# A change to a kernel

A Trainium2 kernel in raw Bass. Each change is traced through the code before it is run; then its result is given, and at the end why.

## The inputs

The reference program's inputs, by name, type and shape:

~~~text
x: float32 [8, 256, 128]
ctx_1024: float32 [8, 512, 128]
g_xattn: float32 [1]
g_ffn: float32 [1]
L0_xattn_ln_gamma: float32 [128]
L0_xattn_ln_beta: float32 [128]
L0_xattn_w_q: float32 [128, 1024]
L0_xattn_w_kv: float32 [128, 2048]
L0_xattn_w_out: float32 [1024, 128]
L0_xattn_b_out: float32 [128]
L0_xattn_gate: float32 [1]
L0_ffn_gate_w: float32 [128, 8]
L0_ffn_w1: float32 [8, 128, 512]
L0_ffn_w2: float32 [8, 512, 128]
~~~

## The kernel

This version passes the check below. Parts that the changes do not touch are left out, as marked.

~~~python
from contextlib import ExitStack
import concourse.bass as bass
from concourse import mybir
F32 = mybir.dt.float32
F32R = mybir.dt.float32r
F16 = mybir.dt.float16
BF16 = mybir.dt.bfloat16
U32 = mybir.dt.uint32
ALU = mybir.AluOpType
ACT = mybir.ActivationFunctionType
AX = mybir.AxisListType
P = 128
def gated_block(nc, x, ctx_1024, g_xattn, g_ffn, ln_gamma, ln_beta, w_q, w_kv, w_out, b_out, gate,
                gate_w, w1, w2, out):
    B, SQ, D = x.shape
    SK = ctx_1024.shape[1]
    INNER = w_q.shape[1]
    DH = 64
    H = INNER // DH
    PAIRS = H // 2
    QT = SQ // P
    KT = SK // P
    TT = B * QT
    E, _, F = w1.shape
    FT = F // P
    CAP = 160
    SLOTS = E * CAP
    ST_TILES = SLOTS // P
    SCALE = float(DH) ** -0.5
    EPS = 1e-5
    KQ = SK + SQ
    H_KHI, H_QHI, H_KLO, H_QLO = 0, SK, KQ, KQ + SK
    HLW = 2 * KQ
    LIFT = 7.0
    AHEAD = 2
    DROPPED = 4096.0
    ROW = 2 * D + 2
    R_X, R_ID, R_PROB = D, 2 * D, 2 * D + 1
    table = nc.dram_tensor("experts_table", (SLOTS, ROW), F32).ap()
    with ExitStack() as ctx:
        def sb(name, shape, dt):
            return ctx.enter_context(nc.sbuf_tensor(name, shape, dt))
        def pb(name, shape, dt=F32):
            return ctx.enter_context(nc.psum_tensor(name, shape, dt))
        def sem(name):
            return ctx.enter_context(nc.semaphore(name))
# ... lines 47 to 53 left out
        w_lo = sb("w_lo", [P, 3 * INNER], F32R)
# ... lines 55 to 60 left out
        HL = sb("HL", [P, 2, HLW], F32R)
        VH = sb("VH", [P, KT, H, DH + 2], F16)
        VL = sb("VL", [P, KT, H, DH], F16)
        P32 = sb("P32", [P, 2, QT, 2 * SK], F32)
        PARTS = sb("PARTS", [P, 2, QT, 2, 2 * SK], F16)
        PT = sb("PT", [P, 2, QT, 2, 2, KT, P], F16)
        parts32 = PARTS[:].rearrange("p a q s n -> p (a q s n)").bitcast(F32)
        wraw = sb("wraw", [P, 3 * INNER], F32)
        MXL = sb("MXL", [P, 2, QT, 2, 2], F32)
        NB = sb("NB", [P, 2, QT, 2], F32)
        rden = sb("rden", [P, 2, 2 * QT], F32)
        O = sb("O", [P, QT, INNER], F32)
        OT = sb("OT", [P, QT * PAIRS, P], F32)
# ... lines 74 to 104 left out
        XN = sb("XN", [P, QT, D], F32)
        XS = sb("XS", [P, SQ], F32)
# ... lines 107 to 148 left out
        w_hi_done = sem("w_hi_done")
        w_lo_done = sem("w_lo_done")
        w_lo_rest_done = sem("w_lo_rest_done")
        xt_psum = sem("xt_psum")
        xt_f32 = sem("xt_f32")
# ... lines 154 to 159 left out
        kq_hi_done = sem("kq_hi_done")
        kq_lo_done = sem("kq_lo_done")
        max_done = sem("max_done")
        bias_done = sem("bias_done")
# ... lines 164 to 208 left out
        def slots(b):
            for hp in range(PAIRS):
                yield b * PAIRS + hp, hp
        def back(b, hp, k):
            return (b, hp - k) if hp >= k else (b - 1, hp - k + PAIRS)
        def is_last(b):
            return isinstance(b, int) and b == B - 1
        def is_first(b):
            return isinstance(b, int) and b == 0
        def each_batch(body):
            for b in range(B):
                body(b)
        def v_group(b, hp):
            if hp >= PAIRS - 2:
                return None if is_last(b) else (b + 1, 0, hp - PAIRS + 2)
            return (b, 0, hp + 2) if hp < 2 else (b, 1, hp - 2)
        OT_STEPS = {4: (0, 0), 6: (0, 1), 0: (1, 2), 2: (1, 3)}
        def ot_group(b, hp):
            if hp not in OT_STEPS or (is_first(b) and OT_STEPS[hp][0]):
                return None
            return (b - OT_STEPS[hp][0], OT_STEPS[hp][1])
        def transposed_value(j):
            return 16 * (j // 2 + 1)
        PROJECT_STEP = 3
        CTX_STEP = 1
        VALUES_BEHIND = 2
        def next_pair(b, hp, k):
            return (b, hp + k) if hp + k < PAIRS else (b + 1, hp + k - PAIRS)
        HALF = INNER // 2
        W_PARTS = [(c, half) for half in range(2) for c in (1, 0, 2)]
        def w_cols(part):
            c, half = W_PARTS[part]
            return slice(c * INNER + half * HALF, c * INNER + (half + 1) * HALF)
        X_STATS_STEP, XN_STEP, X_STEP = 0, 2, 3
        def x_tiles(b):
            return range(b * QT, b * QT + QT)
        def x_bank(b):
            return psEF[:, 768:768 + SQ] if b else psO
        def kq_bank(j):
            return psCD if j == 1 else psEF
        def score_bank(qt):
            return psCD if qt else psAB
        V_BANKS = [psX, psO]
        psV = psEF[:, 0:512]
        FFN_BANKS = [psAB[:, 0:512], psCD[:, 0:512]]
        psEF2 = psEF[:].rearrange("p (i n) -> p i n", i=2)
        STORE_STEP, TOKT_STEP, LOGITS_STEP, RANKS_STEP = 4, 5, 6, 7
        BO_STEP, BIAS_STEP = 2, 3
        ROUTE = 14
        FULL = float(E * CAP - 1)
        OUT_GROUPS = ST_TILES // 2
        ROWS_AFTER = [-(-2 * P * (i + 1) // CAP) - 1 for i in range(OUT_GROUPS)]
        ROWS_BEFORE = [-(-(e + 1) * CAP // (4 * P)) for e in range(E)]
        LATE_ROWS = 3
        block = ctx.enter_context(nc.Block())
        @block.sync
        def _(sp):
            def load_w(part):
                c, half = W_PARTS[part]
                cols = slice(half * HALF, (half + 1) * HALF)
                src = w_q[:, cols] if c == 0 else w_kv[:, (c - 1) * INNER + half * HALF:(c - 1) * INNER + (half + 1) * HALF]
                sp.dma_start(wraw[:, w_cols(part)], src).then_inc(w_in[part], 16)
            sp.dma_start(X1[:, 0:QT, :], x_t[:, 0:QT, :]).then_inc(x_in, 16)
# ... lines 272 to 281 left out
            def x1_store(b):
                sp.wait_ge(x1_done, B - 1 + QT if is_last(b) else b + 1)
                sp.dma_start(out_b[b], x_now).then_inc(x1_out, 16)
            sp.dma_start(bo[:], b_out.rearrange("(o n) -> o n", o=1).to_broadcast([P, D])).then_inc(bo_in, 16)
# ... lines 286 to 290 left out
            def transpose_parts(j, qt):
                par = j % 2
                sp.wait_ge(plo_done, 2 * j + qt + 1)
                if j >= 2 and qt == 0:
                    sp.wait_ge(pv_done, j - 1)
                sp.dma_start_transpose(PT[:, par, qt].rearrange("p s h k n -> p (s h k) n"),
                                       PARTS[:, par, qt].rearrange("p s n -> p (s n)")).then_inc(pt_in[qt][par], 16)
            def batch(b):
                for j, hp in slots(b):
                    if hp == 0 and b == 1:
                        for e in range(E):
                            sp.dma_start(w2s[:, e], w2[e].rearrange("(c p) d -> p c d", p=P)).then_inc(w2_in, 16)
                    if is_first(b) and hp:
                        sp.dma_start(w1s[:, hp, :], w1[hp]).then_inc(exp_w_in, 16)
                    if hp == CTX_STEP + 1 and b + 2 < B:
                        sp.wait_ge(ctxt_psum, b + 2)
                        sp.dma_start(ctx_raw[:], ctx_t[b + 2]).then_inc(ctx_in, 16)
                    for qt in range(QT):
                        transpose_parts(j, qt)
                    if hp == STORE_STEP and not is_first(b):
                        x1_store(b - 1)
            each_batch(batch)
            x1_store(B - 1)
            sp.wait_ge(scattered, 32 + 16 * TT)
            for i in range(3):
                tiles = slice(4 * i, min(4 * i + 4, ST_TILES))
                sp.dma_start(xe[:, tiles, :], table.rearrange("(t p) d -> p t d", p=P)[:, tiles, :]).then_inc(xe_in[i], 16)
            sp.wait_ge(x1_out, 16 * B)
            sp.wait_ge(out_done, 16 * ST_TILES)
        @block.gpsimd
        def _(pool):
# ... lines 322 to 328 left out
            def x_rstd(b):
                ts = slice(b * QT, b * QT + QT)
                if b == 0:
                    pool.wait_ge(xvv_done, 1)
                else:
                    pool.wait_ge(xmv_done, b * QT + QT)
                    pool.tensor_scalar(vv[:, ts], mv[:, ts, 1], 1.0 + EPS, EPS * EPS, ALU.mult, ALU.add).then_inc(xvv_done, 1)
                    pool.wait_ge(xvv_done, b + 1)
                pool.tensor_tensor(rstd[:, ts], vv[:, ts], mhalf[:, ts], ALU.pow).then_inc(xrstd_done, 1)
            def xn(b):
                pool.wait_ge(xrstd_done, b + 1)
                pool.wait_ge(xt_psum, b)
                for q, t in enumerate(x_tiles(b)):
                    pool.tensor_scalar(XN[:, q, :], X1[:, t, :], mv[:, t, 0:1], rstd[:, t:t + 1], ALU.subtract,
                                       ALU.mult).then_inc(xn_done, 1)
            def xt_lo(b):
                pool.wait_ge(xt_hi_done, b + 1)
                pool.tensor_tensor(xT_lo[:, b % 2, :], XS[:], xT_hi[:, b % 2, :].bitcast(F32),
                                   ALU.subtract).then_inc(xt_lo_done, 1)
# ... lines 348 to 363 left out
            for part in range(3, 6):
                cs = w_cols(part)
                pool.wait_ge(w_hi_done, part + 1)
                pool.tensor_tensor(w_lo[:, cs], wraw[:, cs], w_hi[:, cs].bitcast(F32), ALU.subtract)\
                    .then_inc(w_lo_rest_done, 1)
            pool.wait_ge(zeros_done, 1)
            for i in range(2):
# ... lines 371 to 373 left out
            def token_rstd(b):
                if is_last(b):
                    pool.wait_ge(vv_done, b + 1)
                else:
                    pool.wait_ge(mv_done, b * QT + QT)
                    pool.tensor_scalar(vv[:, 0:QT], mv[:, 0:QT, 1], EPS, None, ALU.add).then_inc(vv_done, 1)
                    pool.wait_ge(vv_done, b + 1)
                pool.tensor_tensor(rstd[:, 0:QT], vv[:, 0:QT], mhalf[:, 0:QT], ALU.pow).then_inc(rstd_done, 1)
            def tokens(b):
                pool.wait_ge(rstd_done, b + 1)
                for q in range(QT):
                    pool.tensor_scalar(tok[:, q, :], x_now[:, q, :], mv[:, q, 0:1], rstd[:, q:q + 1], ALU.subtract,
                                       ALU.mult).then_inc(tok_done, 1)
            def mark_first(b):
                pool.wait_ge(route, b * ROUTE + 5)
                for t in range(QT):
                    pool.tensor_scalar(hot[:, t, :], iota_e[:, t, :], place3[:, t, 1:2], None, ALU.is_equal)\
                        .then_inc(hot_done, 1)
            def scatter(b):
                pool.wait_ge(slot_done, b + 1)
                pool.wait_ge(scattered, 32 + b * 16 * QT)
                pool.wait_ge(x1_out, 16 * b + 16)
                pool.tensor_copy(row[:, :, R_ID], ids[:, b * QT:b * QT + QT]).then_inc(id_done, 1)
                pool.wait_ge(id_done, b + 1)
                for t in range(QT):
                    pool.indirect_dma_start(out=table, out_offset=bass.IndirectOffsetOnAxis(slot_now[:, t:t + 1], 0),
                                            in_=row[:, t, :], in_offset=None, bounds_check=SLOTS - 1,
                                            oob_is_err=False).then_inc(scattered, 16)
            def batch(b):
                for j, hp in slots(b):
                    if hp == X_STATS_STEP + 1 and not is_last(b):
                        x_rstd(b + 1)
                    if hp == XN_STEP and not is_last(b):
                        xn(b + 1)
                    if hp == BIAS_STEP:
                        pool.wait_ge(bo_scaled, 1)
                        i = b * QT
                        pool.tensor_tensor(X1[:, i:i + QT, :], X1[:, i:i + QT, :],
                                           bo[:].unsqueeze(1).to_broadcast([P, QT, D]), ALU.add).then_inc(x_biased, 1)
                    if hp == PROJECT_STEP + 1 and not is_first(b):
                        token_rstd(b - 1)
                        tokens(b - 1)
                    if hp == X_STEP + 2 and not is_last(b):
                        xt_lo(b + 1)
                    if hp == 0 and b > 1:
                        scatter(b - 2)
                    for qt in range(QT):
                        par = hp % 2
                        pool.wait_ge(phi_done[qt], j + 1)
                        if j >= 2:
                            pool.wait_ge(pt_in[qt][par], transposed_value(j - 2))
                        pool.tensor_tensor(PARTS[:, par, qt, 1], P32[:, par, qt], PARTS[:, par, qt, 0],
                                           ALU.subtract).then_inc(plo_done, 1)
                    if hp == LOGITS_STEP and not is_first(b):
                        mark_first(b - 1)
            each_batch(batch)
# ... lines 430 to 441 left out
        def _(act):
            def split_w(part):
                cs = w_cols(part)
                act.wait_ge(w_in[part], 16)
                act.activation(w_hi[:, cs], wraw[:, cs], ACT.Copy).then_inc(w_hi_done, 1)
            def xt_hi(b):
                act.wait_ge(xt_psum, b + 1)
                if b:
                    act.wait_ge(xt_lo_done, b)
                act.activation(XS[:], x_bank(b)[:, 0:SQ], ACT.Identity, bias=norm_q[:, 1:2],
                               scale=norm_q[:, 0:1]).then_inc(xt_f32, 1)
                act.wait_ge(xt_f32, b + 1)
                act.activation(xT_hi[:, b % 2, :], XS[:], ACT.Copy).then_inc(xt_hi_done, 1)
            def ctxt_hi(b):
                act.wait_ge(ctxt_psum, b + 1)
                act.activation(cT_hi[:, b % 2, :], psX[:], ACT.Copy).then_inc(ctxt_hi_done, 1)
            def kq_hi(b, hp):
                j = b * PAIRS + hp
                act.wait_ge(kq_psum, j + 1)
                act.activation(HL[:, hp % 2, H_KHI:H_KHI + KQ], kq_bank(j)[:, 0:KQ], ACT.Copy).then_inc(kq_hi_done, 1)
            def v_hi(b, half, kt, bank=psV):
                n = b * 2 * KT + half * KT + kt
                act.wait_ge(v_psum, n + 1)
                act.activation(VH[:, kt, 8 * half:8 * half + 8, 0:DH],
                               bank[:].rearrange("p (h d) -> p h d", d=DH), ACT.Copy).then_inc(v_hi_done, 1)
            def tokt_copy(b, bank=psX):
                act.wait_ge(tokt_psum, b + 1)
                act.activation(tT[:], bank[:, 0:QT * P], ACT.Copy).then_inc(tokt_done, 1)
            def router_exp(b):
                act.wait_ge(route, b * ROUTE + 2)
                act.activation(lexp[:], cand[:], ACT.Exp).then_inc(lexp_done, 1)
            def ot_copy(b, i, bank=psX):
                act.wait_ge(ot_psum, b * 4 + i + 1)
                if i < 2 and not is_first(b):
                    act.wait_ge(proj_psum, b)
                act.activation(OT[:, 4 * i:4 * i + 4, :], bank[:].rearrange("p (t c) -> p t c", c=P),
                               ACT.Copy).then_inc(ot_done, 1)
            def exps(b, hp, qt):
                j = b * PAIRS + hp
                par = hp % 2
                act.wait_ge(bias_done, 2 * j + qt + 1)
                if j >= 2:
                    act.wait_ge(plo_done, 2 * j - 4 + qt + 1)
                for h in range(2):
                    last = act.activation(P32[:, par, qt, SK * h:SK * h + SK], score_bank(qt)[:, SK * h:SK * h + SK],
                                          ACT.Exp, bias=NB[:, par, qt, h:h + 1])
                last.then_inc(exp_done, 1)
            def phi_second(b, hp):
                j = b * PAIRS + hp
                act.wait_ge(exp_done, 2 * j + 2)
                if j >= 2:
                    act.wait_ge(pt_in[1][hp % 2], transposed_value(j - 2))
                act.activation(PARTS[:, hp % 2, 1, 0], P32[:, hp % 2, 1], ACT.Copy).then_inc(phi_done[1], 1)
            split_w(0)
            ctxt_hi(0)
            act.wait_ge(small_in, 32)
            act.activation(norm_q[:], norm_in[:], ACT.Copy, scale=SCALE).then_inc(norm_scaled, 1)
            act.wait_ge(norm_scaled, 1)
            xt_hi(0)
            split_w(1)
            split_w(2)
            kq_hi(0, 0)
            kq_hi(0, 1)
            for part in range(3, 6):
                split_w(part)
            v_hi(0, 0, 0, V_BANKS[0])
            v_hi(0, 0, 1, V_BANKS[1])
            act.wait_ge(tgates_in, 48)
            act.activation(tgates[:], gates[:], ACT.Tanh).then_inc(tgate_done, 1)
            def batch(b):
                for j, hp in slots(b):
                    if not (is_last(b) and hp + AHEAD >= PAIRS):
                        kq_hi(*next_pair(b, hp, AHEAD))
                    exps(b, hp, 0)
                    exps(b, hp, 1)
                    if ot_group(b, hp):
                        ot_copy(*ot_group(b, hp))
                    if hp == CTX_STEP and not is_last(b):
                        ctxt_hi(b + 1)
                    if hp == TOKT_STEP and not is_first(b):
                        tokt_copy(b - 1)
                    if v_group(b, hp):
                        v_hi(*v_group(b, hp))
                    phi_second(b, hp)
                    if hp == X_STEP and not is_last(b):
                        xt_hi(b + 1)
                    if hp == LOGITS_STEP and not is_first(b):
                        router_exp(b - 1)
            each_batch(batch)
            ot_copy(B - 1, 2, psEF[:, 512:1024])
            ot_copy(B - 1, 3, FFN_BANKS[0])
            tokt_copy(B - 1, FFN_BANKS[1])
            router_exp(B - 1)
            def rows_in(i):
                n = min(4, ST_TILES - 4 * i)
                act.wait_ge(xet_psum, i + 1)
                act.activation(xeT[:, 512 * i:512 * i + n * P], FFN_BANKS[i % 2][:, 0:n * P], ACT.Copy).then_inc(xet_done, 1)
            rows_in(0)
            rows_in(1)
            for e in range(E):
                if e == LATE_ROWS:
                    rows_in(2)
                for i in range(2):
                    act.wait_ge(h_psum, 2 * e + i + 1)
                    if e >= 2:
                        act.wait_ge(y_psum, e - 1)
                    act.activation(hT[:, e % 2, 2 * i:2 * i + 2, :],
                                   psEF2[:, i, 0:2 * CAP].rearrange("p (f c) -> p f c", f=2), ACT.Relu).then_inc(h_done, 1)
        @block.vector
        def _(dve):
            def x_moments(b):
                for t in x_tiles(b):
                    dve.bn_stats(stats[:, t, :], X1[:, t, :]).then_inc(xstats_done, 1)
                for t in x_tiles(b):
                    dve.wait_ge(xstats_done, t + 1)
                    dve.bn_aggr(mv[:, t, :], stats[:, t, :]).then_inc(xmv_done, 1)
                dve.wait_ge(xmv_done, b * QT + QT)
                ts = slice(b * QT, b * QT + QT)
                if b == 0:
                    dve.tensor_scalar(vv[:, ts], mv[:, ts, 1], 1.0 + EPS, EPS * EPS, ALU.mult, ALU.add)\
                       .then_inc(xvv_done, 1)
            def split_w(part):
                cs = w_cols(part)
                dve.wait_ge(w_hi_done, part + 1)
                dve.tensor_tensor(w_lo[:, cs], wraw[:, cs], w_hi[:, cs].bitcast(F32), ALU.subtract).then_inc(w_lo_done, 1)
            def xn(b):
                dve.wait_ge(xrstd_done, b + 1)
                for q, t in enumerate(x_tiles(b)):
                    dve.tensor_scalar(XN[:, q, :], X1[:, t, :], mv[:, t, 0:1], rstd[:, t:t + 1], ALU.subtract,
                                      ALU.mult).then_inc(xn_done, 1)
            def xt_lo(b):
                dve.wait_ge(xt_hi_done, b + 1)
                dve.tensor_tensor(xT_lo[:, b % 2, :], XS[:], xT_hi[:, b % 2, :].bitcast(F32),
                                  ALU.subtract).then_inc(xt_lo_done, 1)
            def ctxt_lo(b):
                dve.wait_ge(ctxt_hi_done, b + 1)
                dve.tensor_tensor(cT_lo[:, b % 2, :], psX[:], cT_hi[:, b % 2, :].bitcast(F32), ALU.subtract).then_inc(ctxt_lo_done, 1)
            def kq_lo(b, hp):
                j = b * PAIRS + hp
                dve.wait_ge(kq_hi_done, j + 1)
                hl = HL[:, hp % 2, :]
                dve.tensor_tensor(hl[:, H_KLO:H_KLO + KQ], kq_bank(j)[:, 0:KQ],
                                  hl[:, H_KHI:H_KHI + KQ].bitcast(F32), ALU.subtract).then_inc(kq_lo_done, 1)
            def v_lo(b, half, kt, bank=psV):
                n = b * 2 * KT + half * KT + kt
                dve.wait_ge(v_hi_done, n + 1)
                dve.tensor_tensor(VL[:, kt, 8 * half:8 * half + 8, :], bank[:].rearrange("p (h d) -> p h d", d=DH),
                                  VH[:, kt, 8 * half:8 * half + 8, 0:DH], ALU.subtract).then_inc(v_lo_done, 1)
            def row_max(b, hp, qt):
                j = b * PAIRS + hp
                par = hp % 2
                dve.wait_ge(score_psum, 2 * j + qt + 1)
                dve.tensor_reduce(MXL[:, par, qt, :, 0], score_bank(qt)[:].rearrange("p (h n) -> p h n", h=2), AX.X, ALU.max,
                                  negate=True).then_inc(max_done, 1)
                dve.wait_ge(max_done, 2 * j + qt + 1)
                dve.tensor_reduce(NB[:, par, qt, :], MXL[:, par, qt], AX.X, ALU.add).then_inc(bias_done, 1)
            def phi_first(b, hp):
                j = b * PAIRS + hp
                dve.wait_ge(exp_done, 2 * j + 1)
                if j >= 2:
                    dve.wait_ge(pt_in[0][hp % 2], transposed_value(j - 2))
                dve.tensor_copy(PARTS[:, hp % 2, 0, 0], P32[:, hp % 2, 0]).then_inc(phi_done[0], 1)
            def normalise_heads(b, hp):
                j = b * PAIRS + hp
                sums = psO[:, 0:2 * QT * (DH + 1)].rearrange("p (g d) -> p g d", d=DH + 1)
                dve.wait_ge(pv_done, j + 1)
                dve.reciprocal(rden[:, hp % 2, :], sums[:, :, DH]).then_inc(rden_done, 1)
                dve.wait_ge(rden_done, j + 1)
                if hp % 2 == 0 and not is_first(b):
                    dve.wait_ge(ot_psum, b * 4 - 4 + hp // 2 + 1)
                o = O[:, :, P * hp:P * hp + P].rearrange("p q (h d) -> p h q d", h=2)
                dve.tensor_tensor(o, sums[:, :, 0:DH].rearrange("p (h q) d -> p h q d", h=2),
                                  rden[:, hp % 2, :].rearrange("p (h q) -> p h q", h=2).unsqueeze(3)
                                  .to_broadcast([P, 2, QT, DH]), ALU.mult).then_inc(norm_done, 1)
            def add_attention(b, banks=None):
                dve.wait_ge(proj_psum, b + 1)
                dve.wait_ge(x_biased, b + 1)
                dve.wait_ge(scattered, 32 + b * 16 * QT)
                if banks:
                    for q, bank in enumerate(banks):
                        dve.scalar_tensor_tensor(out=x_now[:, q, :], in0=bank[:, 0:D], scalar=gscale[:, 0:1],
                                                 in1=X1[:, b * QT + q, :], op0=ALU.mult, op1=ALU.add).then_inc(x1_done, 1)
                    return
                dve.scalar_tensor_tensor(out=x_now, in0=psX[:, 0:QT * D].rearrange("p (q d) -> p q d", q=QT),
                                         scalar=gscale[:, 0:1], in1=X1[:, bass.ds(b * QT, QT), :], op0=ALU.mult,
                                         op1=ALU.add).then_inc(x1_done, 1)
            def token_moments(b):
                dve.wait_ge(x1_done, B - 1 + QT if is_last(b) else b + 1)
                dve.tensor_copy(mark[:], gscale[:])
                for q in range(QT):
                    dve.bn_stats(stats[:, q, :], x_now[:, q, :]).then_inc(stats_done, 1)
                dve.wait_ge(stats_done, b * QT + QT)
                dve.tensor_copy(mark[:], gscale[:])
                for q in range(QT):
                    dve.bn_aggr(mv[:, q, :], stats[:, q, :]).then_inc(mv_done, 1)
                dve.wait_ge(mv_done, b * QT + QT)
                if is_last(b):
                    dve.tensor_scalar(vv[:, 0:QT], mv[:, 0:QT, 1], EPS, None, ALU.add).then_inc(vv_done, 1)
            def tokens(b):
                dve.wait_ge(rstd_done, b + 1)
                for q in range(QT):
                    dve.tensor_scalar(tok[:, q, :], x_now[:, q, :], mv[:, q, 0:1], rstd[:, q:q + 1], ALU.subtract,
                                      ALU.mult).then_inc(tok_done, 1)
            def wide(a):
                return a.unsqueeze(2).to_broadcast([P, QT, E])
            def choose(b):
                n = b * ROUTE
                lg = ps_logits.rearrange("p (t e) -> p t e", e=E)
                dve.wait_ge(logit_psum, b + 1)
                dve.tensor_reduce(lmax[:], lg, AX.X, ALU.max).then_inc(route, 1)
                dve.wait_ge(route, n + 1)
                dve.tensor_tensor(cand[:], lg, wide(lmax[:]), ALU.subtract).then_inc(route, 1)
                for t in range(QT):
                    dve.scalar_tensor_tensor(out=winners[:, t, :], in0=lg[:, t, :], scalar=lmax[:, t:t + 1],
                                             in1=iota_e[:, t, :], op0=ALU.is_equal, op1=ALU.mult).then_inc(route, 1)
                dve.wait_ge(route, n + 4)
                dve.tensor_reduce(place3[:, :, 1], winners[:], AX.X, ALU.min).then_inc(route, 1)
            def place(b):
                n = b * ROUTE
                ranks = ps_ranks.rearrange("p (t e) -> p t e", e=E)
                dve.wait_ge(pos_psum, b + 1)
                dve.tensor_tensor(rank_hot[:], ranks[:, 0:QT, :], hot, ALU.mult).then_inc(route, 1)
                dve.tensor_copy(taken[:], ranks[:, QT, :]).then_inc(route, 1)
                dve.wait_ge(lexp_done, b + 1)
                dve.tensor_reduce(lsum[:], lexp[:], AX.X, ALU.add).then_inc(route, 1)
                dve.wait_ge(route, n + 6)
                dve.tensor_reduce(place3[:, :, 0], rank_hot[:], AX.X, ALU.add).then_inc(route, 1)
                dve.wait_ge(route, n + 8)
                dve.reciprocal(prob1[:], lsum[:]).then_inc(route, 1)
                dve.wait_ge(route, n + 9)
                for t in range(QT):
                    dve.tensor_scalar(place3[:, t, 2:3], place3[:, t, 0:1], FULL + CAP, DROPPED, ALU.is_gt, ALU.mult)\
                       .then_inc(route, 1)
                dve.wait_ge(route, n + 10)
                for t in range(QT):
                    dve.tensor_scalar(row[:, t, R_PROB:R_PROB + 1], prob1[:, t:t + 1], tgates[:, 2:3], None, ALU.mult)\
                       .then_inc(route, 1)
                dve.wait_ge(route, n + 14)
                with nc.allow_low_precision(reason="whole numbers below 8192"):
                    dve.tensor_reduce(slot_now[:], place3[:], AX.X, ALU.add).then_inc(slot_done, 1)
            dve.wait_ge(x_in, 16)
            x_moments(0)
            xn(0)
            split_w(0)
            ctxt_lo(0)
            xt_lo(0)
            split_w(1)
            split_w(2)
            kq_lo(0, 0)
            kq_lo(0, 1)
            dve.wait_ge(pool_consts, 2)
            for kt in range(2):
                v_lo(0, 0, kt, V_BANKS[kt])
            def batch(b):
                for j, hp in slots(b):
                    row_max(b, hp, 0)
                    row_max(b, hp, 1)
                    if not (is_last(b) and hp + AHEAD >= PAIRS):
                        kq_lo(*next_pair(b, hp, AHEAD))
                    if hp == PROJECT_STEP and not is_first(b):
                        phi_first(b, hp)
                        add_attention(b - 1)
                        token_moments(b - 1)
                        normalise_heads(*back(b, hp, VALUES_BEHIND))
                    else:
                        if j >= VALUES_BEHIND:
                            normalise_heads(*back(b, hp, VALUES_BEHIND))
                        phi_first(b, hp)
                    if hp == X_STATS_STEP and not is_last(b):
                        if is_first(b):
                            dve.wait_ge(x_rest_in, 16)
                        x_moments(b + 1)
                    if hp == CTX_STEP and not is_last(b):
                        ctxt_lo(b + 1)
                    if v_group(b, hp):
                        v_lo(*v_group(b, hp))
                    if hp == LOGITS_STEP and not is_first(b):
                        choose(b - 1)
                    if hp == RANKS_STEP and not is_first(b):
                        place(b - 1)
                    if is_first(b) and hp == BO_STEP:
                        dve.wait_ge(tgate_done, 1)
                        dve.tensor_tensor(gscale[:], tgates[:, 0:1], tgates[:, 1:2], ALU.mult).then_inc(gscale_done, 1)
                        dve.wait_ge(gscale_done, 1)
                        dve.wait_ge(bo_in, 16)
                        dve.tensor_scalar(bo[:], bo[:], gscale[:, 0:1], None, ALU.mult).then_inc(bo_scaled, 1)
                        dve.wait_ge(ident_zero, 4)
                        dve.wait_ge(pool_consts, 5)
            each_batch(batch)
            normalise_heads(B - 1, PAIRS - 2)
            normalise_heads(B - 1, PAIRS - 1)
            add_attention(B - 1, [psX, psEF[:, 0:512]])
            token_moments(B - 1)
            tokens(B - 1)
            choose(B - 1)
            place(B - 1)
            for i in range(3):
                dve.wait_ge(xe_in[i], 16)
            dve.tensor_scalar(empty[:], xe[:, :, R_ID], 0.0, DROPPED, ALU.is_equal, ALU.mult).then_inc(target_done, 1)
            dve.wait_ge(target_done, 1)
            dve.scalar_tensor_tensor(out=target[:], in0=xe[:, :, R_ID], scalar=-1.0, in1=empty[:], op0=ALU.add,
                                     op1=ALU.add).then_inc(target_done, 1)
            def y_rows(i):
                dve.wait_ge(yrow_psum, i + 1)
                for n in range(2):
                    t = 2 * i + n
                    dve.scalar_tensor_tensor(out=yrows[:, t, :], in0=FFN_BANKS[i % 2][:, P * n:P * n + P],
                                             scalar=xe[:, t, R_PROB:R_PROB + 1], in1=xe[:, t, R_X:R_X + D],
                                             op0=ALU.mult, op1=ALU.add).then_inc(final_done, 1)
            for e in range(E):
                dve.wait_ge(y_psum, e + 1)
                dve.tensor_copy(yT[:, e * CAP:(e + 1) * CAP], [psO, psX][e % 2][:, 0:CAP]).then_inc(y_done, 1)
                for i in range(OUT_GROUPS):
                    if ROWS_AFTER[i] == e:
                        y_rows(i)
        @block.tensor
        def _(pe):
            def matmul3(dst, hi_l, lo_l, hi_r, lo_r):
                pe.matmul(dst, hi_l, hi_r, start=True, stop=False)
                pe.matmul(dst, hi_l, lo_r, start=False, stop=False)
                return pe.matmul(dst, lo_l, hi_r, start=False, stop=True)
            x_free = [None]
            ef_free = []
            def wait_x(free_when):
                if x_free[0]:
                    pe.wait_ge(*x_free[0])
                x_free[0] = free_when
            def ctx_transposes(b):
                pe.wait_ge(ctx_in, 16 * b + 16)
                wait_x((ctxt_lo_done, b + 1))
                for kt in range(KT):
                    last = pe.transpose(psX[:, P * kt:P * kt + P], ctx_raw[:, kt, :], ident[:])
                last.then_inc(ctxt_psum, 1)
            def k_project(b, hp):
                j = b * PAIRS + hp
                if j == AHEAD:
                    pe.wait_ge(kq_lo_done, 1)
                elif j > AHEAD:
                    pe.wait_ge(kq_lo_done, j)
                    for free_when in ef_free:
                        pe.wait_ge(*free_when)
                    ef_free.clear()
                pe.wait_ge(ctxt_lo_done, b + 1)
                k_cols = slice(INNER + P * hp, INNER + P * hp + P)
                matmul3(kq_bank(j)[:, 0:SK], w_hi[:, k_cols], w_lo[:, k_cols], cT_hi[:, b % 2, :], cT_lo[:, b % 2, :])
            def q_project(b, hp):
                q_cols = slice(P * hp, P * hp + P)
                if hp == 0:
                    pe.wait_ge(xt_lo_done, b + 1)
                matmul3(kq_bank(b * PAIRS + hp)[:, SK:KQ], w_hi[:, q_cols], w_lo[:, q_cols], xT_hi[:, b % 2, :],
                        xT_lo[:, b % 2, :])\
                    .then_inc(kq_psum, 1)
            def v_project(b, half, kt, bank=psV, behind=None):
                v_free = (v_lo_done, b * 2 * KT + half * KT + kt + 1)
                if behind is not None:
                    pe.wait_ge(kq_lo_done, min(behind + 1, B * PAIRS))
                    ef_free.append(v_free)
                elif bank is psX:
                    wait_x(v_free)
                else:
                    pe.wait_ge(xt_f32, 1)
                pe.wait_ge(ctxt_lo_done, b + 1)
                cs = slice(P * kt, P * kt + P)
                ws = slice(2 * INNER + 512 * half, 2 * INNER + 512 * half + 512)
                matmul3(bank[:], cT_hi[:, b % 2, cs], cT_lo[:, b % 2, cs], w_hi[:, ws], w_lo[:, ws]).then_inc(v_psum, 1)
            def scores(b, hp, qt):
                j = b * PAIRS + hp
                hl = HL[:, hp % 2, :]
                if qt == 0:
                    pe.wait_ge(kq_lo_done, j + 1)
                elif j == 0:
                    pe.wait_ge(kq_lo_done, 2)
                if j:
                    pe.wait_ge(exp_done, 2 * j - 2 + qt + 1)
                for k, q in ((H_KHI, H_QHI), (H_KLO, H_QHI), (H_KHI, H_QLO)):
                    for h in range(2):
                        rows = slice(64 * h, 64 * h + 64)
                        last = pe.matmul(score_bank(qt)[:, SK * h:SK * h + SK], hl[rows, q + P * qt:q + P * qt + P],
                                         hl[rows, k:k + SK], start=(q == H_QHI and k == H_KHI), stop=(q == H_QLO))
                last.then_inc(score_psum, 1)
            def values(b, hp):
                j = b * PAIRS + hp
                par = hp % 2
                if j:
                    pe.wait_ge(norm_done, j)
                else:
                    pe.wait_ge(row_consts, 1)
                if hp % 4 == 0:
                    pe.wait_ge(v_lo_done, b * 2 * KT + KT * (hp // 4 + 1))
                for qt in range(QT):
                    pe.wait_ge(pt_in[qt][par], transposed_value(j))
                    for h in range(2):
                        head = 2 * hp + h
                        g = (h * QT + qt) * (DH + 1)
                        for kt in range(KT):
                            phi, plo = PT[:, par, qt, 0, h, kt, :], PT[:, par, qt, 1, h, kt, :]
                            first_, last_ = kt == 0, kt == KT - 1
                            pe.matmul(psO[:, g:g + DH + 1], phi, VH[:, kt, head, 0:DH + 1], start=first_, stop=False)
                            pe.matmul(psO[:, g:g + DH], phi, VL[:, kt, head, :], start=False, stop=False)
                            last = pe.matmul(psO[:, g:g + DH + 1], plo, VH[:, kt, head, 0:DH + 1], start=False,
                                             stop=last_)
                last.then_inc(pv_done, 1)
            def o_transposes(b, i, bank=psX):
                if bank is psX:
                    wait_x((ot_done, b * 4 + i + 1))
                pe.wait_ge(norm_done, b * PAIRS + 2 * i + 2)
                for n in range(4):
                    pair, qt = divmod(4 * i + n, QT)
                    last = pe.transpose(bank[:, P * n:P * n + P], O[:, qt, P * pair:P * pair + P], ident[:])
                last.then_inc(ot_psum, 1)
            def tok_transposes(b, bank=psX):
                if bank is psX:
                    wait_x((tokt_done, b + 1))
                pe.wait_ge(tok_done, b * QT + QT)
                for q in range(QT):
                    last = pe.transpose(bank[:, P * q:P * q + P], tok[:, q, :], ident[:])
                last.then_inc(tokt_psum, 1)
            def logits(b, behind=None):
                if behind is not None:
                    pe.wait_ge(kq_lo_done, behind + 1)
                    ef_free.append((route, b * ROUTE + 4))
                pe.wait_ge(tokt_done, b + 1)
                pe.wait_ge(exp_w_in, 16 + 16 * E)
                for q in range(QT):
                    last = pe.matmul(ps_logits[:, E * q:E * q + E], tT[:, P * q:P * q + P], gw[:], start=True, stop=True)
                last.then_inc(logit_psum, 1)
            def ranks(b):
                if not is_last(b):
                    wait_x((route, b * ROUTE + 7))
                pe.wait_ge(hot_done, QT * (b + 1))
                if b:
                    pe.wait_ge(route, (b - 1) * ROUTE + 7)
                else:
                    pe.wait_ge(pool_consts, 5)
                carried = taken[:].unsqueeze(1).to_broadcast([P, QT + 1, E])
                pe.matmul(ps_ranks.rearrange("p (t e) -> p t e", e=E), ident[:], carried, start=True, stop=False)
                for i, (counts, c) in enumerate(((tri, 2), (ones_bf, 1), (ones_bf, 0))):
                    last = pe.matmul(ps_ranks, counts[:], hot_padded[:, c:c + QT + 1, :].rearrange("p t e -> p (t e)"),
                                     start=False, stop=(i == 2))
                last.then_inc(pos_psum, 1)
            def project_last(b, pairs):
                if not pairs[0]:
                    pe.wait_ge(*x_free[0])
                pe.wait_ge(ot_done, b * 4 + (pairs[-1] + 1) // 2)
                for qt in range(QT):
                    dst = [psX, psEF][qt][:, 0:D]
                    for pair in pairs:
                        last = pe.matmul(dst, OT[:, pair * QT + qt, :], wo[:, pair, :], start=(pair == 0),
                                         stop=(pair == PAIRS - 1))
                if pairs[-1] == PAIRS - 1:
                    last.then_inc(proj_psum, 1)
            def project(b):
                wait_x((x1_done, b + 1))
                pe.wait_ge(ot_done, b * 4 + 4)
                pe.wait_ge(wo_in, 16)
                for qt in range(QT):
                    dst = psX[:, D * qt:D * qt + D]
                    for pair in range(PAIRS):
                        last = pe.matmul(dst, OT[:, pair * QT + qt, :], wo[:, pair, :], start=(pair == 0),
                                         stop=(pair == PAIRS - 1))
                last.then_inc(proj_psum, 1)
            pe.wait_ge(ident_ready, 1)
            def x_transposes(b, behind=None):
                if b:
                    pe.wait_ge(kq_lo_done, behind + 1)
                    ef_free.append((xt_f32, b + 1))
                pe.wait_ge(xn_done, b * QT + QT)
                for q in range(QT):
                    last = pe.transpose(x_bank(b)[:, P * q:P * q + P], XN[:, q, :], ident[:])
                last.then_inc(xt_psum, 1)
            ctx_transposes(0)
            x_transposes(0)
            pe.wait_ge(w_lo_done, 1)
            k_project(0, 0)
            pe.wait_ge(w_lo_done, 2)
            q_project(0, 0)
            k_project(0, 1)
            q_project(0, 1)
            pe.wait_ge(w_lo_done, 3)
            v_project(0, 0, 0, psX)
            v_project(0, 0, 1, psO)
            def batch(b):
                for j, hp in slots(b):
                    ahead = not (is_last(b) and hp + AHEAD >= PAIRS)
                    scores(b, hp, 0)
                    scores(b, hp, 1)
                    if ahead:
                        if is_first(b) and hp == 2:
                            pe.wait_ge(w_lo_rest_done, 3)
                        k_project(*next_pair(b, hp, AHEAD))
                        q_project(*next_pair(b, hp, AHEAD))
                    if ot_group(b, hp):
                        o_transposes(*ot_group(b, hp))
                    if hp == PROJECT_STEP and not is_first(b):
                        project(b - 1)
                    if hp == CTX_STEP and not is_last(b):
                        ctx_transposes(b + 1)
                    if hp == TOKT_STEP and not is_first(b):
                        tok_transposes(b - 1)
                    if j >= VALUES_BEHIND:
                        values(*back(b, hp, VALUES_BEHIND))
                    if v_group(b, hp):
                        v_project(*v_group(b, hp), behind=j + AHEAD)
                    if hp == RANKS_STEP and not is_first(b):
                        ranks(b - 1)
                    if hp == X_STEP and not is_last(b):
                        x_transposes(b + 1, j + AHEAD)
                    if hp == LOGITS_STEP and not is_first(b):
                        logits(b - 1, min(j + AHEAD, B * PAIRS - 1))
                if is_last(b):
                    values(b, PAIRS - 2)
                    pe.wait_ge(kq_lo_done, B * PAIRS)
                    for free_when in ef_free:
                        pe.wait_ge(*free_when)
                    o_transposes(b, 2, psEF[:, 512:1024])
                    project_last(b, range(PAIRS - 2))
                    values(b, PAIRS - 1)
                    o_transposes(b, 3, FFN_BANKS[0])
                    project_last(b, range(PAIRS - 2, PAIRS))
                    tok_transposes(b, FFN_BANKS[1])
                    logits(b)
                    ranks(b)
            each_batch(batch)
            pe.wait_ge(w2_in, 16 * E)
            def rows_in(i):
                pe.wait_ge(xe_in[i], 16)
                if i == 2:
                    pe.wait_ge(xet_done, 1)
                for n in range(min(4, ST_TILES - 4 * i)):
                    last = pe.transpose(FFN_BANKS[i % 2][:, P * n:P * n + P], xe[:, 4 * i + n, 0:D], ident[:])
                last.then_inc(xet_psum, 1)
            def rows_out(i):
                pe.wait_ge(y_done, ROWS_AFTER[i] + 1)
                pe.wait_ge(xet_done, 3)
                if i >= 2:
                    pe.wait_ge(final_done, 2 * (i - 1))
                for n in range(2):
                    s = 2 * i + n
                    last = pe.transpose(FFN_BANKS[i % 2][:, P * n:P * n + P], yT[:, P * s:P * s + P], ident[:])
                last.then_inc(yrow_psum, 1)
            def up(e):
                for i in range(2):
                    if e:
                        pe.wait_ge(h_done, 2 * e - 1 + i)
                    for f in (2 * i, 2 * i + 1):
                        last = pe.matmul(psEF2[:, i, (f % 2) * CAP:(f % 2) * CAP + CAP], w1s[:, e, P * f:P * f + P],
                                         xeT[:, e * CAP:(e + 1) * CAP], start=True, stop=True)
                    last.then_inc(h_psum, 1)
            def down(e):
                pe.wait_ge(h_done, 2 * e + 2)
                if e >= 2:
                    pe.wait_ge(y_done, e - 1)
                for f in range(FT):
                    last = pe.matmul([psO, psX][e % 2][:, 0:CAP], w2s[:, e, f, :], hT[:, e % 2, f, :],
                                     start=(f == 0), stop=(f == FT - 1))
                last.then_inc(y_psum, 1)
            rows_in(0)
            rows_in(1)
            for e in range(E):
                if e == LATE_ROWS:
                    rows_in(2)
                pe.wait_ge(xet_done, ROWS_BEFORE[e])
                up(e)
                if e:
                    down(e - 1)
                for i in range(OUT_GROUPS - 1):
                    if ROWS_AFTER[i] == e - 2:
# ... lines 1009 to 1013 left out
_INS = ['x', 'ctx_1024', 'g_xattn', 'g_ffn', 'L0_xattn_ln_gamma', 'L0_xattn_ln_beta', 'L0_xattn_w_q',
        'L0_xattn_w_kv', 'L0_xattn_w_out', 'L0_xattn_b_out', 'L0_xattn_gate', 'L0_ffn_gate_w',
        'L0_ffn_w1', 'L0_ffn_w2']
_OUTS = [((8, 256, 128), 'float32')]
def kernel(**inputs):
# ... lines 1019 to 1024 left out
    for name in _INS:
        a = _np.ascontiguousarray(inputs[name])
        arrays[f"in_{name}_dram"] = a
        args[name] = nc.dram_tensor(f"in_{name}_dram", a.shape, _mybir.dt.from_np(a.dtype), kind="ExternalInput").ap()
    for i, (shape, dtype) in enumerate(_OUTS):
        dt = _mybir.dt.from_np(_np.dtype(dtype))
        out = nc.dram_tensor(f"out_{i}_dram", shape, dt, kind="ExternalOutput").ap()
# ... lines 1032 to 1038 left out
~~~

## The check

Each version is built for the chip and then run in the instruction-level simulator with its race detector on. The run must end, and the outputs must be finite and agree with the reference within bounds. A version can fail by a data race, a semaphore race, a deadlock, NaN or inf, wrong values, a read of memory that it has not written, or a refusal by the build. The simulator fills memory that was never written with NaN and refuses most reads of bytes that still belong to an earlier tile.

## Change 1, to the kernel above

~~~diff
--- before.py
+++ after.py
@@ -510,21 +510,21 @@
             act.activation(tgates[:], gates[:], ACT.Tanh).then_inc(tgate_done, 1)
             def batch(b):
                 for j, hp in slots(b):
+                    if v_group(b, hp):
+                        v_hi(*v_group(b, hp))
+                    if hp == X_STEP and not is_last(b):
+                        xt_hi(b + 1)
+                    exps(b, hp, 0)
+                    exps(b, hp, 1)
                     if not (is_last(b) and hp + AHEAD >= PAIRS):
                         kq_hi(*next_pair(b, hp, AHEAD))
-                    exps(b, hp, 0)
-                    exps(b, hp, 1)
+                    phi_second(b, hp)
                     if ot_group(b, hp):
                         ot_copy(*ot_group(b, hp))
                     if hp == CTX_STEP and not is_last(b):
                         ctxt_hi(b + 1)
                     if hp == TOKT_STEP and not is_first(b):
                         tokt_copy(b - 1)
-                    if v_group(b, hp):
-                        v_hi(*v_group(b, hp))
-                    phi_second(b, hp)
-                    if hp == X_STEP and not is_last(b):
-                        xt_hi(b + 1)
                     if hp == LOGITS_STEP and not is_first(b):
                         router_exp(b - 1)
             each_batch(batch)
@@ -694,29 +694,26 @@
                 v_lo(0, 0, kt, V_BANKS[kt])
             def batch(b):
                 for j, hp in slots(b):
+                    if j and not (is_last(b) and hp + AHEAD > PAIRS):
+                        kq_lo(*next_pair(b, hp, AHEAD - 1))
                     row_max(b, hp, 0)
+                    if v_group(b, hp):
+                        v_lo(*v_group(b, hp))
+                    if hp == LOGITS_STEP and not is_first(b):
+                        choose(b - 1)
                     row_max(b, hp, 1)
-                    if not (is_last(b) and hp + AHEAD >= PAIRS):
-                        kq_lo(*next_pair(b, hp, AHEAD))
+                    if j >= VALUES_BEHIND:
+                        normalise_heads(*back(b, hp, VALUES_BEHIND))
+                    phi_first(b, hp)
                     if hp == PROJECT_STEP and not is_first(b):
-                        phi_first(b, hp)
                         add_attention(b - 1)
                         token_moments(b - 1)
-                        normalise_heads(*back(b, hp, VALUES_BEHIND))
-                    else:
-                        if j >= VALUES_BEHIND:
-                            normalise_heads(*back(b, hp, VALUES_BEHIND))
-                        phi_first(b, hp)
                     if hp == X_STATS_STEP and not is_last(b):
                         if is_first(b):
                             dve.wait_ge(x_rest_in, 16)
                         x_moments(b + 1)
                     if hp == CTX_STEP and not is_last(b):
                         ctxt_lo(b + 1)
-                    if v_group(b, hp):
-                        v_lo(*v_group(b, hp))
-                    if hp == LOGITS_STEP and not is_first(b):
-                        choose(b - 1)
                     if hp == RANKS_STEP and not is_first(b):
                         place(b - 1)
                     if is_first(b) and hp == BO_STEP:
@@ -774,9 +771,7 @@
                 last.then_inc(ctxt_psum, 1)
             def k_project(b, hp):
                 j = b * PAIRS + hp
-                if j == AHEAD:
-                    pe.wait_ge(kq_lo_done, 1)
-                elif j > AHEAD:
+                if j >= AHEAD:
                     pe.wait_ge(kq_lo_done, j)
                     for free_when in ef_free:
                         pe.wait_ge(*free_when)
@@ -925,6 +920,15 @@
                     ahead = not (is_last(b) and hp + AHEAD >= PAIRS)
                     scores(b, hp, 0)
                     scores(b, hp, 1)
+                    behind = min(j + AHEAD - 1, B * PAIRS - 1)
+                    if v_group(b, hp):
+                        v_project(*v_group(b, hp), behind=behind)
+                    if hp == X_STEP and not is_last(b):
+                        x_transposes(b + 1, behind)
+                    if hp == LOGITS_STEP and not is_first(b):
+                        logits(b - 1, behind)
+                    if j >= VALUES_BEHIND:
+                        values(*back(b, hp, VALUES_BEHIND))
                     if ahead:
                         if is_first(b) and hp == 2:
                             pe.wait_ge(w_lo_rest_done, 3)
@@ -938,16 +942,8 @@
                         ctx_transposes(b + 1)
                     if hp == TOKT_STEP and not is_first(b):
                         tok_transposes(b - 1)
-                    if j >= VALUES_BEHIND:
-                        values(*back(b, hp, VALUES_BEHIND))
-                    if v_group(b, hp):
-                        v_project(*v_group(b, hp), behind=j + AHEAD)
                     if hp == RANKS_STEP and not is_first(b):
                         ranks(b - 1)
-                    if hp == X_STEP and not is_last(b):
-                        x_transposes(b + 1, j + AHEAD)
-                    if hp == LOGITS_STEP and not is_first(b):
-                        logits(b - 1, min(j + AHEAD, B * PAIRS - 1))
                 if is_last(b):
                     values(b, PAIRS - 2)
                     pe.wait_ge(kq_lo_done, B * PAIRS)
~~~

### Trace

1. The diff, hunk by hunk.
   - ACT `batch`: `v_hi` and `xt_hi` move ahead of `exps`; `kq_hi` moves after them; `phi_second` moves before `ot_copy`. Touches VH, XS, xT_hi, HL, P32, PARTS; psEF, psAB, psCD.
   - DVE `batch`: `kq_lo` for pair j+1 now opens slot j (it was pair j+2, after the row maxima). `v_lo` and `choose` sit between the two `row_max` calls. `normalise_heads` always precedes `phi_first`.
   - PE `k_project`: one branch, `if j >= AHEAD`, waiting `kq_lo_done` ≥ j and draining `ef_free`.
   - PE `batch`, added: `behind = min(j + AHEAD - 1, ...)`, then `v_project`, `x_transposes`, `logits` and `values` placed before the `ahead` block.
   - PE `batch`, removed: the same four calls from after that block.

2. Sizes. `v_group` gives hp 0,1 → (b,0,2),(b,0,3); hp 2..5 → (b,1,0..3); hp 6,7 → (b+1,0,0..1). So KT=4, SK=512, KQ=768, PAIRS=8, B=8, QT=2. psV is psEF columns 0:512; K sits at 0:512, Q at 512:768, x at 768:1024.

3. ACT order: can it deadlock? In slot 0, `v_hi(0,0,2)` waits `v_psum` ≥ 3. PE runs scores(0,0), scores(0,1), then `v_project` with behind=1, waiting `kq_lo_done` ≥ 2, met in the DVE prologue. In slot 10, `v_hi` waits a `v_project` needing `kq_lo_done` ≥ 12. That is `kq_lo` of pair 11, opening DVE slot 10, after `kq_hi` of pair 11 at the end of ACT slot 9. No cycle there. In slot 3, `xt_hi(1)` waits `x_transposes(1)`, whose `xn_done` comes from Pool slot 2, which needs only x_rstd(1) and earlier phi work.

4. `kq_lo` counts. The prologue makes 2. Slot 1 does pair 2, slot j does pair j+1; in the last batch hp=6 does pair 63 and hp=7 is skipped (7+2 > 8). The total is 64. `scores` of pair j needs j+1, reached at the start of DVE slot j-1. HL halves: `kq_hi` of pair j+2 waits `kq_psum`, which follows scores(j) on PE, where matmuls complete in program order. The half is free by then.

5. DVE order. `v_lo` waits `v_hi_done`, and ACT does that copy before `exps`, so it does not need `row_max(…,1)`. `choose(b-1)` at hp 7 waits `logit_psum`; `logits` precedes `values` and `k_project` on PE and needs `tokt_done` from ACT slot 5. At hp 3, `normalise_heads` of pair j-2 waits `pv_done`, from `values` ahead of `k_project`; `add_attention` then waits for `project`, which does not depend on later DVE work. Nothing circular.

6. `k_project` waits: the pair in slot 0 is pair 2, now waiting `kq_lo_done` ≥ 2 plus `v_lo_done` ≥ 3 from `ef_free`. The v group is issued before it, so the drain protects psEF columns 0:512. In a middle slot, `logits` adds `(route, n+4)` and `x_transposes` adds `xt_f32`, both drained by the same slot's `k_project`. For PSUM the bank sequence is v(j), then K/Q of pair j+2 after `v_lo`, then v(j+1) after `kq_lo` of j+2. The Trainium skill's PSUM page says two engines must not touch one bank and quadrant at once; these waits separate them.

7. VH reuse. `v_hi(b+1,0,0)` at hp 6 overwrites heads 0–7, last read by values(b,3) in slot 5, earlier on PE than the `v_project` being waited for. `v_hi(b,1,0)` at hp 2 overwrites heads 8–15, last read by values(b-1,7) in slot 1. values(b,0) needs `v_lo_done` ≥ 8b+4, reached in slot 1. All covered.

8. Moved read of the weights. `v_project` passed by the line `if is_first(b) and hp == 2:` / `pe.wait_ge(w_lo_rest_done, 3)`, which remains in front of `k_project`. Does any v group in slot 2 need that wait? In batch 0, hp=2, `v_group` returns (0,1,0). Then `ws = slice(2 * INNER + 512 * half, ...)` = 2560:3072 with half=1, and `matmul3(..., w_hi[:, ws], w_lo[:, ws])` reads `w_lo[:, 2560:3072]`.
   W_PARTS lists half 0 as parts 0–2 and half 1 as (1,1),(0,1),(2,1), parts 3–5. Columns 2560:3072 are part 5. Their writer is Pool: `for part in range(3, 6)` with `.then_inc(w_lo_rest_done, 1)`. DVE's `split_w` is called only for 0, 1, 2. Before the change the wait of 3 came before `k_project` and so before this v group. Now it comes after.

9. Does another wait order Pool's part 5 before this read?
   - `kq_lo_done` ≥ 4 (behind=3): DVE slot 2 opens with it; DVE slots 0 and 1 wait on scores, ACT and ctxt work, and `phi_first` waits on `pt_in` only for j ≥ 2.
   - `exp_done` ≥ 3 and 4 in scores(2): exps(0) and exps(1) wait `plo_done` only for j ≥ 2.
   - `ctxt_lo_done` ≥ 1 and `w_lo_done` ≥ 3 come from DVE.
   - `values(0)`, which waits `pt_in` and hence Pool's `plo_done`, is now after `v_project` in slot 2. `xn_done` for batch 1 is waited in slot 3. The `pool_consts` ≥ 5 wait is at the end of DVE slot 2, too late.
   - `pool_consts` ≥ 2 is waited in the DVE prologue; its increments are in left-out lines. `scattered` starting from 32 fits the two-trip loop after the w_lo loop being two table-clearing DMAs, so nothing printed places a `pool_consts` increment after part 5.
   - `w_hi` part 5 is safe: ACT writes it before `exps(0)`, and `w_hi_done` only starts Pool's subtraction.
   So nothing printed orders Pool's write of `w_lo[:, 2560:3072]` before PE's read. The engines run independently except for semaphores, as the Trainium skill's architecture page states.

10. Other moved weights. Pairs 0–3 use half 0 columns and `w_lo_done`; slots 0 and 1 read v part 2. Slot 2's `k_project` of pair 4 keeps its wait. Only (0,1,0) is exposed; later groups follow the wait.

11. Weighing. The missing order in slot 2 of batch 0 exists on every schedule. Should Pool be late in time, the same read could take unwritten bytes, but Pool has three short subtractions and likely finishes before slot 2, so the race report should come first. The forecast is a data race on `w_lo` between Pool's part 5 write and PE's v projection.

Verdict before the run: it fails with a data race (chance of passing: 5 in 100).

### Result

The version failed with a data race.

~~~text
RaceCondition: Single-core race (core 0)
READ(w_lo) without proper synchronization with prior op WRITE(w_lo) which is Pool instruction #21, but this READ is only synchronized with Pool instructions through #10.
Prior Instruction I-468 :  PL TensorTensor wait:S[w_hi_done]>=6 out=[dt.float32r@w_lo_set+2560:[[3072, 128], [1, 512]]] in=[dt.float32@wraw_set+2560:[[3072, 128], [1, 512]], dt.float32@w_hi_set+2560:[[3072, 128], [1, 512]]] op=AluOpType.subtract  update:S[w_lo_rest_done]++1
Current Instruction I-4135 :  PE Matmult out=[dt.float32@psEF_set:[[1024, 128], [1, 512]]] in=[dt.float32r@w_lo_set+2560:[[3072, 128], [1, 512]], dt.float32r@cT_hi_set:[[1024, 128], [1, 128]]] start_tensor_calc=False stop_tensor_calc=False tile_size=(128, 128) tile_position=(0, 0) 
~~~

## Trying a fix

Steps 8 and 9 found this fault: PE's `READ(w_lo)` at offset 2560, width 512, lacks order after Pool instruction #21, whose subtraction raises `w_lo_rest_done`; PE is synchronized only through Pool #10. The wait for 3 must precede slot 2's `v_project`, which also keeps it before `k_project`.

~~~diff
--- before.py
+++ after.py
@@ -921,4 +921,6 @@
                     scores(b, hp, 0)
                     scores(b, hp, 1)
+                    if is_first(b) and hp == 2:
+                        pe.wait_ge(w_lo_rest_done, 3)
                     behind = min(j + AHEAD - 1, B * PAIRS - 1)
                     if v_group(b, hp):
@@ -931,6 +933,4 @@
                         values(*back(b, hp, VALUES_BEHIND))
                     if ahead:
-                        if is_first(b) and hp == 2:
-                            pe.wait_ge(w_lo_rest_done, 3)
                         k_project(*next_pair(b, hp, AHEAD))
                         q_project(*next_pair(b, hp, AHEAD))
~~~

The wait for 3 now covers Pool's parts 3 to 5 before the first PE read of any of them. Their producer waits need `w_hi_done` up to 6, which ACT raises in its prologue, so no cycle appears. The same wait already gated slot 2's `k_project`; no count changes. Buffer reuse and the `ef_free` drains recount cleanly. The remaining risk is a second race, hidden so far, around bank layouts in left-out lines. Chance of passing: 88 in 100.

The patched version passed the check.

The run confirms that `pe.wait_ge(w_lo_rest_done, 3)` before slot 2's `v_project` closes the race, and no second fault shows; the patched version was not run on a chip. It cures the fault and adds no more order than needed: part 5 raises the third increment. It gives up only starting that projection before Pool's write. The hunk removing the later wait was not tested alone. The forecast's "no cycle appears" rests partly on left-out Pool lines before the loop.

## Why change 1 failed

The rule is the Trainium skill's, on its architecture page: engines run independently and only semaphores order them. Before the change the wait stood ahead of `k_project`, and `v_project` came later in PE's stream, so program order extended the wait to it. Moving `values` below `v_project` also took its `pt_in` wait out of the way. A chip could therefore read stale or unwritten weights if Pool were late (not run).

The trace in hindsight. The forecast of the trace was right, and by the true cause.

Two side remarks are false. Step 3 says Pool's slot 2 work "needs only x_rstd(1) and earlier phi work"; `xn(1)` also waits `xt_psum` ≥ 1, which PE's prologue meets, so no deadlock follows. Step 5 puts `choose(b-1)` at hp 7, but `LOGITS_STEP` is 6, so it runs at hp 6, in the same slot as `logits`; hp 7 is `RANKS_STEP`, where `place` runs. The order argued there still holds.

Step 9's reading of `pool_consts` and `scattered` leaned on left-out lines; the message settles that they do not order this read after the write. That Pool would likely finish early was a guess, and neither run settles it on a chip. The patched version passed, which bears out steps 4 to 7 and 10 as far as the check reaches, apart from the hp named in step 5.

To carry over. When a call moves up in an engine's stream past a wait, whether direct or inside another call, list every operand slice the moved call reads or writes and find what still orders it after the earlier accesses that conflict with it; the wait may sit in front of a different call, with program order carrying it to the moved one.
